# A change to a kernel

A Trainium2 kernel in Tile for eight cores. Each change is traced through the code before it is run; then its result is given, and at the end why.

## The inputs

The reference program's inputs, by name, type and shape, before any split over the cores:

~~~text
x: bfloat16 [8, 512, 32, 32]
L0_conv_Wq: bfloat16 [512, 512]
L0_conv_bq: bfloat16 [512]
L0_conv_Wk: bfloat16 [512, 512]
L0_conv_bk: bfloat16 [512]
L0_conv_Wv: bfloat16 [512, 512]
L0_conv_bv: bfloat16 [512]
L0_conv_Wp: bfloat16 [512, 512]
L0_conv_bp: bfloat16 [512]
L1_conv_g_w: bfloat16 [256, 512]
L1_conv_g_b: bfloat16 [256]
L1_conv_theta_w: bfloat16 [256, 512]
L1_conv_theta_b: bfloat16 [256]
L1_conv_phi_w: bfloat16 [256, 512]
L1_conv_phi_b: bfloat16 [256]
L1_conv_W_w: bfloat16 [512, 256]
L1_conv_W_b: bfloat16 [512]
L1_conv_gamma: bfloat16 [512]
L1_conv_beta: bfloat16 [512]
~~~

## The kernel

This version passes the check below.

~~~python
from contextlib import ExitStack
import concourse.bass as bass
import concourse.tile as tile
from concourse import mybir
from concourse.libnrt import (
    PhysicalAddress,
    get_dma_mask_from_physical,
    logical_to_physical_core_id,
)
from concourse.masks import make_identity
BF = mybir.dt.bfloat16
F32 = mybir.dt.float32
ALU = mybir.AluOpType
ACTF = mybir.ActivationFunctionType
AX = mybir.AxisListType
PE = mybir.EngineType.PE
DVE = mybir.EngineType.DVE
ACT = mybir.EngineType.Activation
POOL = mybir.EngineType.Pool
P = 128
NB = 8
C = 512
N = 1024
HALF = 512
EPS = 1e-5
RZ_LO = 1e-20
RZ_HI = 1e20
M_ALL = NB * N
WARM = 8
def input_shard_spec():
    return {"x": (("core_a", "core_b", "hbm"), None, None, None)}
def kernel(tc, ins, outs):
    nc = tc.nc
    with ExitStack() as ctx:
        _emit(ctx, tc, nc, ins, outs[0])
def _emit(ctx, tc, nc, ins, out):
    cp = ctx.enter_context(tc.tile_pool(name="consts", bufs=1))
    wk = ctx.enter_context(tc.tile_pool(name="work", bufs=2))
    psM = ctx.enter_context(tc.tile_pool(name="psM", bufs=2, space=bass.MemoryType.PSUM))
    psS_ctx = tc.tile_pool(name="psS", bufs=3, space=bass.MemoryType.PSUM)
    psS = psS_ctx.__enter__()
    late_pool = []
    pid = nc.partition_id()
    xin = ins["x"][:].rearrange("b (k p) h w -> p (b k) (h w)", p=P)
    x = cp.tile([P, 4, N], BF, name="x")
    wkT = cp.tile([P, 4, C], BF, name="wkT")
    wqT = cp.tile([P, 4, C], BF, name="wqT")
    wvT = cp.tile([P, 4, C], BF, name="wvT")
    wpT = cp.tile([P, 4, C], BF, name="wpT")
    tpwT = cp.tile([P, 4, C], BF, name="tpwT")
    gwT = cp.tile([P, 4, 256], BF, name="gwT")
    wwT = cp.tile([P, 2, C], BF, name="wwT")
    gwN = cp.tile([P, 2, C], BF, name="gwN")
    def wload(dst, src, lo, hi, base=0):
        nc.sync.dma_start_transpose(out=dst[:, :, base + lo:base + hi], in_=src[lo:hi, :])
    def col(name, key, k, eng):
        t = cp.tile([P, k], BF, name=name + "_b")
        eng.dma_start(out=t[:], in_=ins[key][:].rearrange("(k p) -> p k", p=P))
        return t
    warm = cp.tile([P, HALF], BF, name="warm")
    nc.vector.memset(warm[:], 0.0)
    wload(wkT, ins["L0_conv_Wk"], 0, 128)
    def xload(eng, k, hh):
        eng.dma_start(out=x[:, k:k + 2, hh * HALF:(hh + 1) * HALF], in_=xin[:, k:k + 2, hh * HALF:(hh + 1) * HALF])
    for k, hh in ((0, 0), (2, 0), (0, 1)):
        xload(nc.scalar, k, hh)
    wload(wqT, ins["L0_conv_Wq"], 0, 128)
    xload(nc.sync, 2, 1)
    bv = cp.tile([P, C], BF, name="bv")
    nc.scalar.dma_start(out=bv[:], in_=ins["L0_conv_bv"][:].unsqueeze(0).broadcast_to([P, C]))
    wload(wvT, ins["L0_conv_Wv"], 0, 256)
    wload(wkT, ins["L0_conv_Wk"], 128, 256)
    wload(wqT, ins["L0_conv_Wq"], 128, 256)
    wload(wkT, ins["L0_conv_Wk"], 256, 512)
    wload(wqT, ins["L0_conv_Wq"], 256, 512)
    wload(wvT, ins["L0_conv_Wv"], 256, 512)
    wload(wpT, ins["L0_conv_Wp"], 0, 512)
    wload(tpwT, ins["L1_conv_theta_w"], 0, 256)
    wload(tpwT, ins["L1_conv_phi_w"], 0, 256, base=256)
    wload(gwT, ins["L1_conv_g_w"], 0, 256)
    wload(wwT, ins["L1_conv_W_w"], 0, 512)
    nc.sync.dma_start(out=gwN[:], in_=ins["L1_conv_g_w"][:].rearrange("(k p) c -> p k c", p=P))
    ident = cp.tile([P, P], BF, name="ident")
    make_identity(nc, ident[:])
    bk_b = col("bk", "L0_conv_bk", 4, nc.gpsimd)
    bq_b = col("bq", "L0_conv_bq", 4, nc.gpsimd)
    ones = cp.tile([P, P], BF, name="ones")
    nc.gpsimd.memset(ones[:], 1.0)
    mhalf = cp.tile([P, 1], F32, name="mhalf")
    nc.gpsimd.memset(mhalf[:], -0.5)
    late = [("bp", "L0_conv_bp", 4), ("gb", "L1_conv_g_b", 2), ("wb", "L1_conv_W_b", 4),
            ("gamma", "L1_conv_gamma", 4), ("beta", "L1_conv_beta", 4)]
    late_b = [col(n, k, w, nc.sync) for n, k, w in late]
    tpb = cp.tile([P, C], BF, name="tpb")
    nc.sync.dma_start(out=tpb[:, 0:256], in_=ins["L1_conv_theta_b"][:].unsqueeze(0).broadcast_to([P, 256]))
    nc.sync.dma_start(out=tpb[:, 256:512], in_=ins["L1_conv_phi_b"][:].unsqueeze(0).broadcast_to([P, 256]))
    def cast(name, t):
        f = cp.tile([P, t.shape[1]], F32, name=name)
        nc.vector.tensor_copy(f[:], t[:])
        return f
    K = [cp.tile([P, N], BF, name=f"K{p}") for p in range(4)]
    V = cp.tile([P, 8, 8, 66], BF, name="V")
    nc.gpsimd.memset(V[:, :, :, 64:65], 1.0)
    oT = cp.tile([P, 4, 8, P], BF, name="oT")
    O = [cp.tile([P, 4, HALF], BF, name=f"O{h}") for h in range(2)]
    x1 = [cp.tile([P, 4, HALF], BF, name=f"x1_{h}") for h in range(2)]
    tp = [cp.tile([P, C], BF, name=f"tp{i}") for i in range(8)]
    g = [cp.tile([P, 2, HALF], BF, name=f"g{h}") for h in range(2)]
    rz = cp.tile([P, 8, 8], F32, name="rz")
    z = [cp.tile([P, N], BF, name=f"z{j}") for j in range(4)]
    st = [cp.tile([P, 2, 2], F32, name=f"st{j}") for j in range(4)]
    zall = [cp.tile([P, 7, N], BF, name=f"zall{j}") for j in range(4)]
    stall = [cp.tile([P, 8, 2, 2], F32, name=f"stall{j}") for j in range(4)]
    Q = {}
    E = {}
    AVs = {}
    def mtile():
        return psM.tile([P, 512], F32, name="pm", tag="pm")
    def bank():
        return psS.tile([P, 2, 512], F32, name="s", tag="s")
    turn = [0]
    def tbank():
        turn[0] += 1
        if late_pool and turn[0] % 4:
            return late_pool[0].tile([P, 512], F32, name="t", tag="t", bufs=6)
        return mtile()
    def acc(pm, ops, lo=0, hi=None):
        n = len(ops)
        for k in range(lo, n if hi is None else hi):
            nc.tensor.matmul(pm, lhsT=ops[k][0], rhs=ops[k][1], start=k == 0, stop=k == n - 1)
    def kops(p, h):
        return [(wkT[:, k, p * P:(p + 1) * P], x[:, k, h * HALF:(h + 1) * HALF]) for k in range(4)]
    def e_K(pm, p, h):
        nc.vector.tensor_scalar(out=K[p][:, h * HALF:(h + 1) * HALF], in0=pm,
                                scalar1=bk[:, p:p + 1], scalar2=None, op0=ALU.add)
    def u_K(p, h):
        pm = mtile()
        acc(pm[:], kops(p, h))
        e_K(pm[:], p, h)
    def qops(p, h):
        return [(wqT[:, k, p * P:(p + 1) * P], x[:, k, h * HALF:(h + 1) * HALF]) for k in range(4)]
    def e_Q(pm, p, h):
        Q[(p, h)] = q = wk.tile([P, HALF], BF, name="Q", tag="Q", bufs=3)
        nc.vector.tensor_scalar(out=q[:], in0=pm, scalar1=bq[:, p:p + 1], scalar2=None, op0=ALU.add)
    def u_Q(p, h):
        pm = mtile()
        acc(pm[:], qops(p, h))
        e_Q(pm[:], p, h)
    def vstep(pm, mb, c):
        acc(pm, [(x[:, k, mb * P:(mb + 1) * P], wvT[:, k, c * 256:(c + 1) * 256]) for k in range(4)])
    def e_V(pm, mb, c):
        nc.vector.tensor_tensor(
            out=V[:, mb:mb + 2, 4 * c:4 * c + 4, 0:64], in0=pm.rearrange("p (m h d) -> p m h d", m=2, d=64),
            in1=bv[:, c * 256:(c + 1) * 256].rearrange("p (h d) -> p h d", d=64).unsqueeze(1).broadcast_to([P, 2, 4, 64]),
            op=ALU.add)
    def new_E(p, h):
        E[(p, h)] = wk.tile([P, 8, 2, HALF], BF, name="E", tag="E", bufs=2)
    def qk(p, h, m):
        if m == 0:
            new_E(p, h)
        s = bank()
        q = Q[(p, h)]
        for j in range(2):
            nc.tensor.matmul(s[:, j, :], lhsT=K[p][64 * j:64 * j + 64, m * P:(m + 1) * P],
                             rhs=q[64 * j:64 * j + 64, :], start=True, stop=True)
        return s
    def ex(s, p, h, m):
        nc.scalar.activation(out=E[(p, h)][:, m, :, :], in_=s[:], func=ACTF.Exp, scale=0.125)
    def avv(pm):
        return pm[:, 0:260].rearrange("p (b d) -> p b d", d=65)
    def m_AV(pm, p, h, j, nbs):
        e = E[(p, h)]
        for nb in nbs:
            acc(avv(pm)[:, nb, :], [(e[:, m, j, nb * P:(nb + 1) * P], V[:, m, 2 * p + j, 0:65]) for m in range(8)])
    def e_AV(pm, p, h, j):
        hd = 2 * p + j
        r = rz[:, hd, 4 * h:4 * h + 4]
        nc.vector.reciprocal(out=r, in_=avv(pm)[:, :, 64])
        nc.vector.tensor_tensor(out=oT[:, p, 4 * h:4 * h + 4, j * 64:j * 64 + 64], in0=avv(pm)[:, :, 0:64],
                                in1=r.unsqueeze(2).broadcast_to([P, 4, 64]), op=ALU.mult)
    def u_AV(p, h, j):
        pm = tbank()
        m_AV(pm, p, h, j, range(4))
        e_AV(pm, p, h, j)
    def u_D(p, h):
        nc.sync.dma_start_transpose(out=O[h][:, p, :].rearrange("c (b n) -> c b n", n=P),
                                    in_=oT[:, p, 4 * h:4 * h + 4, :].rearrange("n b c -> n (b c)"))
    def u_T(p, h):
        pm = tbank().bitcast(BF)
        for nb in range(4):
            nc.tensor.transpose(pm[:, nb * P:(nb + 1) * P], oT[:, p, 4 * h + nb, :], ident[:])
        nc.vector.tensor_copy(O[h][:, p, :], pm[:, 0:512])
    def pops(oc, h):
        return [(wpT[:, k, oc * P:(oc + 1) * P], O[h][:, k, :]) for k in range(4)]
    def e_P(pm, oc, h):
        nc.vector.scalar_tensor_tensor(out=x1[h][:, oc, :], in0=pm, scalar=bp[:, oc:oc + 1],
                                       in1=x[:, oc, h * HALF:(h + 1) * HALF], op0=ALU.add, op1=ALU.add)
    def u_P(oc, h):
        pm = tbank()
        acc(pm[:], pops(oc, h))
        e_P(pm[:], oc, h)
    def tops(i):
        h, nb = divmod(i, 4)
        return [(x1[h][:, k, nb * P:(nb + 1) * P], tpwT[:, k, :]) for k in range(4)]
    def e_TP(pm, i):
        nc.vector.tensor_tensor(out=tp[i][:], in0=pm, in1=tpb[:], op=ALU.add)
    def u_TP(i):
        pm = tbank()
        acc(pm[:], tops(i))
        e_TP(pm[:], i)
    def gops(gc, h):
        return [(gwT[:, k, gc * P:(gc + 1) * P], x1[h][:, k, :]) for k in range(4)]
    def e_G(pm, gc, h, act):
        if act:
            nc.scalar.activation(out=g[h][:, gc, :], in_=pm, func=ACTF.Identity, bias=gb[:, gc:gc + 1])
        else:
            nc.vector.tensor_scalar(out=g[h][:, gc, :], in0=pm, scalar1=gb[:, gc:gc + 1], scalar2=None, op0=ALU.add)
    def u_G(gc, h, act=False):
        pm = tbank()
        acc(pm[:], gops(gc, h))
        e_G(pm[:], gc, h, act)
    f = cp.tile([P, 2, 256], BF, name="f")
    okt = cp.tile([P, 64], F32, name="okt")
    cnt = cp.tile([P, 1], F32, name="cnt")
    badp = cp.tile([P, 1], BF, name="badp")
    badc = cp.tile([P, 1], F32, name="badc")
    badall = cp.tile([P, NB], F32, name="badall")
    flag = cp.tile([P, 1], mybir.dt.int32, name="flag")
    a2 = cp.tile([P, 2, C], BF, name="a2")
    A0 = cp.tile([P, 4, P], BF, name="A0")
    wb0 = cp.tile([P, 1], F32, name="wb0")
    def fops(cc):
        return [(tp[i][:, cc * P:(cc + 1) * P], tp[i][:, 256:512]) for i in range(8)]
    def e_f(pm, cc):
        if cc == 0:
            nc.vector.tensor_scalar(out=f[:, cc, :], in0=pm, scalar1=1.0 / N, scalar2=None, op0=ALU.mult)
        else:
            nc.scalar.activation(out=f[:, cc, :], in_=pm, func=ACTF.Copy, scale=1.0 / N)
    def aops(dc, lo, hi):
        return [(f[:, cc, dc * P:(dc + 1) * P], wwT[:, cc, lo:hi]) for cc in range(2)]
    def e_a2(pm, dc, lo, hi):
        if dc == 0:
            nc.vector.tensor_copy(a2[:, dc, lo:hi], pm)
        else:
            nc.scalar.copy(out=a2[:, dc, lo:hi], in_=pm)
    def slow_attention():
        for h in range(2):
            for p in range(4):
                if h == 0:
                    u_K(p, 0)
                    u_K(p, 1)
                u_Q(p, h)
                new_E(p, h)
                q, e = Q[(p, h)], E[(p, h)]
                nc.vector.tensor_scalar(out=q[:], in0=q[:], scalar1=0.125, scalar2=None, op0=ALU.mult)
                for j in range(2):
                    lo, hi = 64 * j, 64 * j + 64
                    for nb in range(4):
                        s = [tbank() for _ in range(2)]
                        nm = wk.tile([P, 2], F32, name="nm", tag="nm")
                        for c in range(2):
                            nc.tensor.matmul(s[c][:], lhsT=q[lo:hi, nb * P:(nb + 1) * P],
                                             rhs=K[p][lo:hi, c * HALF:(c + 1) * HALF], start=True, stop=True)
                            nc.vector.tensor_reduce(out=nm[:, c:c + 1], in_=s[c][:], axis=AX.X, op=ALU.max, negate=True)
                        nc.vector.tensor_tensor(out=nm[:, 0:1], in0=nm[:, 0:1], in1=nm[:, 1:2], op=ALU.min)
                        en = z[nb]
                        for c in range(2):
                            nc.scalar.activation(out=en[:, c * HALF:(c + 1) * HALF], in_=s[c][:], func=ACTF.Exp,
                                                 bias=nm[:, 0:1])
                        pt = tbank().bitcast(BF)
                        for m in range(8):
                            nc.tensor.transpose(pt[:, m * P:(m + 1) * P], en[:, m * P:(m + 1) * P], ident[:])
                        nc.scalar.copy(out=e[:, :, j, nb * P:(nb + 1) * P],
                                       in_=pt[:, 0:1024].rearrange("p (m n) -> p m n", n=P))
                u_AV(p, h, 0)
                u_AV(p, h, 1)
                u_T(p, h)
    def part(opsf, ids, hi):
        pms = []
        for i in ids:
            o = opsf(i)
            pm = tbank()[:, 0:o[0][1].shape[-1]]
            acc(pm, o, 0, hi)
            pms.append(pm)
        return pms
    def rest(opsf, evac, ids, pms, lo):
        for pm, i in zip(pms, ids):
            acc(pm, opsf(i), lo)
            evac(pm, i)
    zpm = []
    def flag_check():
        rzf = rz[:].rearrange("p a b -> p (a b)")
        nc.vector.tensor_scalar(out=okt[:], in0=rzf, scalar1=RZ_LO, scalar2=None, op0=ALU.is_ge)
        nc.vector.scalar_tensor_tensor(out=okt[:], in0=rzf, scalar=RZ_HI, in1=okt[:], op0=ALU.is_le, op1=ALU.mult,
                                       accum_out=cnt[:])
        nc.vector.tensor_scalar(out=badp[:], in0=cnt[:], scalar1=64.0, scalar2=None, op0=ALU.is_lt)
    def flag_sum():
        pm = tbank()
        nc.tensor.matmul(pm[:, 0:1], lhsT=ones[:], rhs=badp[:], start=True, stop=True)
        nc.vector.tensor_copy(badc[:], pm[:, 0:1])
    def tail(first):
        p1, eP1 = (lambda oc: pops(oc, 1)), (lambda pm, oc: e_P(pm, oc, 1))
        if first:
            pa = part(p1, (0, 1), 3)
            u_T(3, 1)
            flag_check()
            pa += part(p1, (2, 3), 3)
            rest(p1, eP1, range(4), pa, 3)
        else:
            for oc in range(4):
                for h in range(2):
                    u_P(oc, h)
            for i in range(4):
                u_TP(i)
        pa = part(tops, (4, 5), 3)
        rest(tops, e_TP, (4, 5), pa, 3)
        u_TP(6)
        u_TP(7)
        if first:
            flag_sum()
        for cc in range(2):
            pm = part(fops, (cc,), 8)[0]
            e_f(pm, cc)
        zpm[:] = [tbank() for _ in range(2)]
        for h in range(2):
            nc.tensor.matmul(zpm[h][:], lhsT=ident[:], rhs=x1[h][:, 0, :], start=True, stop=False)
        for dc in range(2):
            pm = part(lambda d: aops(d, 0, P), (dc,), 2)[0]
            e_a2(pm, dc, 0, P)
        gpm = tbank()
        acc(gpm[:], gops(0, 0), 0, 2)
        for i in range(2):
            pm = tbank()
            for k in range(2):
                acc(pm[:, k * P:(k + 1) * P],
                    [(gwN[:, dc, (2 * i + k) * P:(2 * i + k + 1) * P], a2[:, dc, 0:P]) for dc in range(2)])
            src = pm[:, 0:2 * P].rearrange("p (k c) -> p k c", k=2)
            if i == 0:
                nc.vector.tensor_copy(A0[:, 0:2, :], src)
            else:
                nc.scalar.copy(out=A0[:, 2:4, :], in_=src)
        pm = tbank()
        acc(pm[:, 0:1], [(a2[:, dc, 0:P], late_b[1][:, dc:dc + 1]) for dc in range(2)])
        nc.vector.tensor_tensor(out=wb0[:], in0=pm[:, 0:1], in1=wb[:, 0:1], op=ALU.add)
        acc(gpm[:], gops(0, 0), 2)
        e_G(gpm[:], 0, 0, True)
    def a2_rest():
        for dc in range(2):
            pm = tbank()[:, 0:C - P]
            acc(pm, aops(dc, P, C))
            e_a2(pm, dc, P, C)
    def zstage(js):
        for j in js:
            if j == 1:
                a2_rest()
                u_G(1, 0, act=True)
                u_G(0, 1, act=True)
                u_G(1, 1, act=True)
            if j == 0:
                pms, bias = zpm, wb0[:]
            else:
                pms, bias = [tbank() for _ in range(2)], wb[:, j:j + 1]
                for h in range(2):
                    nc.tensor.matmul(pms[h][:], lhsT=ident[:], rhs=x1[h][:, j, :], start=True, stop=False)
            for h in range(2):
                pm = pms[h][:]
                if j == 0:
                    ops = [(A0[:, k, :], x1[h][:, k, :]) for k in range(4)]
                else:
                    ops = [(a2[:, dc, j * P:(j + 1) * P], g[h][:, dc, :]) for dc in range(2)]
                for i, (l, r) in enumerate(ops):
                    nc.tensor.matmul(pm, lhsT=l, rhs=r, start=False, stop=i == len(ops) - 1)
                zs = z[j][:, h * HALF:(h + 1) * HALF]
                sq = wk.tile([P, HALF], BF, name="sq", tag="sq")
                if j == 0 and h == 1:
                    nc.vector.tensor_scalar(out=zs, in0=pm, scalar1=bias, scalar2=0.0, op0=ALU.add,
                                            op1=ALU.add, accum_out=st[j][:, 0, h:h + 1])
                    nc.vector.scalar_tensor_tensor(out=sq[:], in0=zs, scalar=1.0, in1=zs, op0=ALU.mult, op1=ALU.mult,
                                                   accum_out=st[j][:, 1, h:h + 1])
                else:
                    nc.scalar.activation(out=zs, in_=pm, func=ACTF.Identity, bias=bias,
                                         accum_out=st[j][:, 0, h:h + 1])
                    nc.scalar.activation(out=sq[:], in_=pm, func=ACTF.Square, bias=bias,
                                         accum_out=st[j][:, 1, h:h + 1])
    def split(ops, evac, cost):
        box = []
        def one():
            box.append(mtile())
            acc(box[0][:, 0:ops()[0][1].shape[-1]], ops(), 0, 2)
        def two():
            o = ops()
            pm = box[0][:, 0:o[0][1].shape[-1]]
            acc(pm, o, 2)
            evac(pm)
        return [(cost / 2, one), (cost / 2, two)]
    def av1(p, h, j, last):
        box = []
        def one():
            box.append(mtile())
            m_AV(box[0], p, h, j, (0, 1))
        def two():
            m_AV(box[0], p, h, j, (2, 3))
            e_AV(box[0], p, h, j)
            if last:
                u_D(p, h)
        return [(0.58, one), (0.58, two)]
    def av_(p, h):
        return av1(p, h, 0, False) + av1(p, h, 1, True)
    def Us(ops, evac):
        return split(ops, evac, 1.05)
    def UK_(p, h):
        return Us(lambda: kops(p, h), lambda pm: e_K(pm, p, h))
    def UQ_(p, h):
        return Us(lambda: qops(p, h), lambda pm: e_Q(pm, p, h))
    def UP(oc, h):
        return Us(lambda: pops(oc, h), lambda pm: e_P(pm, oc, h))
    def UTP(i):
        return Us(lambda: tops(i), lambda pm: e_TP(pm, i))
    def UV(mb, c):
        box = []
        def one():
            box.append(mtile())
            vstep(box[0][:, 0:256], mb, c)
        def two():
            vstep(box[0][:, 256:512], mb + 1, c)
            e_V(box[0][:], mb, c)
        return [(0.53, one), (0.53, two)]
    VA = [UV(mb, 0) for mb in (0, 2, 4, 6)]
    VB = [UV(mb, 1) for mb in (0, 2, 4, 6)]
    memo = {}
    def once(fn):
        def get(*a):
            if (fn, a) not in memo:
                memo[(fn, a)] = fn(*a)
            return memo[(fn, a)]
        return get
    av, UK, UQ = once(av_), once(UK_), once(UQ_)
    fill = {
        0: UK(1, 0) + UK(1, 1) + UQ(1, 0) + VA[0] + VA[1] + VA[2] + VA[3],
        1: UK(2, 0) + UK(2, 1) + UQ(2, 0) + VB[0] + av(0, 0),
        2: UK(3, 0) + UK(3, 1) + UQ(3, 0) + VB[1] + VB[2] + av(1, 0),
        3: VB[3] + UQ(0, 1) + av(2, 0),
        4: UQ(1, 1) + av(3, 0) + UQ(2, 1),
        5: UQ(3, 1) + av(0, 1) + UP(0, 0) + UP(1, 0),
        6: UP(2, 0) + UP(3, 0) + av(1, 1) + UTP(0) + UTP(1),
        7: UTP(2) + av(2, 1),
    }
    units = []
    for kk in range(8):
        total = sum(c for c, _ in fill[kk])
        at = 0.0
        for c, u in fill[kk]:
            at += c
            units.append((8 * kk + 8.0 * at / total - 0.01, u))
    units += [(64, lambda: u_TP(3))]
    with tc.manual_schedule(engines={PE, DVE, ACT}):
        wps = bank()
        for i in range(WARM):
            nc.tensor.matmul(wps[:, i % 2, :], lhsT=warm[:, 0:P], rhs=warm[:], start=True, stop=True)
        bk = cast("bk", bk_b)
        bq = cast("bq", bq_b)
        u_K(0, 0)
        u_Q(0, 0)
        u_K(0, 1)
        done = 0
        cast_late = False
        for t0 in range(0, 64, 3):
            ts = [(t // 8 % 4, t // 32, t % 8) for t in range(t0, min(t0 + 3, 64))]
            ss = [qk(*t) for t in ts]
            for s, t in zip(ss, ts):
                ex(s, *t)
            if t0 >= 15 and not cast_late:
                cast_late = True
                bp, gb, wb, gamma, beta = [cast(n, t) for (n, _, _), t in zip(late, late_b)]
                nc.vector.tensor_scalar(out=gamma[:], in0=gamma[:], scalar1=float(M_ALL) ** 0.5, scalar2=None,
                                        op0=ALU.mult)
            while done < len(units) and units[done][0] <= min(t0 + 3, 64):
                units[done][1]()
                done += 1
        psS_ctx.__exit__(None, None, None)
        late_pool.append(ctx.enter_context(tc.tile_pool(name="psT", bufs=1, space=bass.MemoryType.PSUM)))
        u_AV(3, 1, 0)
        u_AV(3, 1, 1)
        tail(True)
        zstage((0, 1, 2, 3))
    gate = cp.tile([P, 3], BF, name="gate")
    nc.gpsimd.tensor_copy(gate[:], O[1][:, 0:3, HALF - 1])
    near = (1, 2, 3)
    engines = {}
    p0 = logical_to_physical_core_id(0, 0)
    for r in range(1, NB):
        engines[r] = get_dma_mask_from_physical(logical_to_physical_core_id(r, 0), p0).bit_count()
    def exchange(first):
        shared = [t[:] for t in zall] + [t[:, 0:7] for t in stall] + ([badall[:]] if first else [])
        with tc.collective(replica_groups=[list(range(NB))], shared_outs=shared, sems=14 if first else 13) as cc:
            s_st, s_a, s_b, s_loc = cc.sems[0:4], cc.sems[4:8], cc.sems[8:12], cc.sems[12]
            if first:
                cc.remote_dma_broadcast_einops(badall[:].unsqueeze(2), badc[:], remote_sem=cc.sems[13],
                                               repeat="R p f -> S p R f")
            for arm in tc.SwitchCoreId([POOL], n=128):
                me = int(arm) % 128
                r = arm.logical % 8
                dst = logical_to_physical_core_id(arm.logical - r, arm.node_id_4)
                pa = PhysicalAddress.from_phys(dst, node_id=arm.node_id_4)
                if r == 0:
                    cc.wait_entry_barrier(synchronizes=shared)
                    continue
                mask = get_dma_mask_from_physical(me, dst)
                to = dict(pid=pa.pnc, routing_id=pa.rid, dma_engine_mask=mask, local_sem=s_loc)
                for j in range(4):
                    cc.remote_dma(stall[j][:, r - 1], st[j][:], remote_sem=s_st[j], **to)
                    cc.remote_dma(zall[j][:, r - 1, :], z[j][:], remote_sem=(s_a if r in near else s_b)[j], **to)
                cc.wait_inc(s_loc, 8 * mask.bit_count(), acquire_for_writing=[t[:] for t in st + z],
                            block_collective=True)
            n_st = sum(engines.values())
            n_a = sum(engines[r] for r in near)
            n_b = n_st - n_a
            if first:
                cc.wait_inc(cc.sems[13], 16, acquire=[badall[:]])
                nc.vector.tensor_reduce(out=flag[:], in_=badall[:], axis=AX.X, op=ALU.max)
            with tc.If(pid == 0):
                ov = out[:].rearrange("b (k p) h w -> k p b (h w)", p=P)
                with tc.manual_schedule(engines={DVE, POOL}):
                    for j in range(4):
                        nc.vector.tensor_copy(stall[j][:, 7], st[j][:])
                        cc.wait_inc(s_st[j], n_st, acquire=[stall[j][:, 0:7]])
                        tot = wk.tile([P, 2], F32, name="tot", tag="tot")
                        nc.vector.tensor_reduce(out=tot[:], in_=stall[j][:].rearrange("p r s h -> p s r h"),
                                                axis=AX.XY, op=ALU.add)
                        var = wk.tile([P, 1], F32, name="var", tag="var")
                        nc.vector.scalar_tensor_tensor(out=var[:], in0=tot[:, 0:1], scalar=1.0 / M_ALL, in1=tot[:, 0:1],
                                                       op0=ALU.mult, op1=ALU.mult)
                        nc.vector.scalar_tensor_tensor(out=var[:], in0=tot[:, 1:2], scalar=M_ALL * EPS, in1=var[:],
                                                       op0=ALU.add, op1=ALU.subtract)
                        rstd = wk.tile([P, 1], F32, name="rstd", tag="rstd")
                        nc.gpsimd.tensor_tensor(out=rstd[:], in0=var[:], in1=mhalf[:], op=ALU.pow)
                        mg = wk.tile([P, 1], F32, name="mg", tag="mg")
                        nc.vector.scalar_tensor_tensor(out=mg[:], in0=tot[:, 0:1], scalar=1.0 / M_ALL,
                                                       in1=gamma[:, j:j + 1], op0=ALU.mult, op1=ALU.mult)
                        sc = wk.tile([P, 2], F32, name="sc", tag="sc")
                        nc.vector.tensor_tensor(out=sc[:, 0:1], in0=rstd[:], in1=gamma[:, j:j + 1], op=ALU.mult)
                        nc.vector.scalar_tensor_tensor(out=sc[:, 1:2], in0=rstd[:], scalar=mg[:],
                                                       in1=beta[:, j:j + 1], op0=ALU.mult, op1=ALU.subtract)
                        for b in range(NB):
                            if b == 1:
                                cc.wait_inc(s_a[j], n_a, acquire=[zall[j][:, 0:3, :]])
                            if b == 4:
                                cc.wait_inc(s_b[j], n_b, acquire=[zall[j][:, 3:7, :]])
                            src = z[j][:] if b == 0 else zall[j][:, b - 1, :]
                            dst = K[j][:] if b == 0 else src
                            w = HALF if j == 0 and b == 0 else N
                            for lo in range(0, N, w):
                                nc.vector.tensor_scalar(out=dst[:, lo:lo + w], in0=src[:, lo:lo + w], scalar1=sc[:, 0:1],
                                                        scalar2=sc[:, 1:2], op0=ALU.mult, op1=ALU.subtract)
                                (nc.sync if first else nc.gpsimd).dma_start(out=ov[j, :, b, lo:lo + w],
                                                                            in_=dst[:, lo:lo + w])
    exchange(True)
    bad = nc.values_load(flag[0:1, 0:1], engines=[PE, DVE, ACT, POOL])
    with tc.If(bad):
        with tc.manual_schedule(engines={PE, DVE, ACT}):
            slow_attention()
            tail(False)
            zstage((0, 1, 2, 3))
        exchange(False)
~~~

## The check

Each version is built for the chip and then run in the instruction-level simulator with its race detector on. The run must end, and the outputs must be finite and agree with the reference within bounds. A version can fail by a data race, a semaphore race, a deadlock, NaN or inf, wrong values, a read of memory that it has not written, or a refusal by the build. The simulator fills memory that was never written with NaN and refuses most reads of bytes that still belong to an earlier tile. Tile gives a tile its slot at its first write; tiles of one tag take their slots in the order in which the code first writes them, while other ready work may be reordered; a deadlock over slots is found when the kernel is built. The race detector takes semaphore waits and drains, with what follows from them, as order. Queue order serves between TensorE's matmuls and transposes, except in the row-tile case below; on another engine it does not order a compute instruction's write after an earlier compute instruction's read, whatever the distance. It also counts as data races, when nothing orders them, two engines on one PSUM bank and 32-partition quadrant, reads included; two matmuls from different row tiles of one tiling mode into one bank and quadrant; and two Pool instructions in which different Q7 cores both read or both write the same 16 partitions, the cores being counted from each operand's start partition. A wait on an engine's compute instruction covers its earlier compute instructions. Most reads of SBUF or PSUM bytes last written under another tensor's name are refused, padding included.

## Change 1, to the kernel above

~~~diff
--- before.py
+++ after.py
@@ -48,7 +48,6 @@
     wvT = cp.tile([P, 4, C], BF, name="wvT")
     wpT = cp.tile([P, 4, C], BF, name="wpT")
     tpwT = cp.tile([P, 4, C], BF, name="tpwT")
-    gwT = cp.tile([P, 4, 256], BF, name="gwT")
     wwT = cp.tile([P, 2, C], BF, name="wwT")
     gwN = cp.tile([P, 2, C], BF, name="gwN")
     def wload(dst, src, lo, hi, base=0):
@@ -77,7 +76,6 @@
     wload(wpT, ins["L0_conv_Wp"], 0, 512)
     wload(tpwT, ins["L1_conv_theta_w"], 0, 256)
     wload(tpwT, ins["L1_conv_phi_w"], 0, 256, base=256)
-    wload(gwT, ins["L1_conv_g_w"], 0, 256)
     wload(wwT, ins["L1_conv_W_w"], 0, 512)
     nc.sync.dma_start(out=gwN[:], in_=ins["L1_conv_g_w"][:].rearrange("(k p) c -> p k c", p=P))
     ident = cp.tile([P, P], BF, name="ident")
@@ -105,12 +103,11 @@
     O = [cp.tile([P, 4, HALF], BF, name=f"O{h}") for h in range(2)]
     x1 = [cp.tile([P, 4, HALF], BF, name=f"x1_{h}") for h in range(2)]
     tp = [cp.tile([P, C], BF, name=f"tp{i}") for i in range(8)]
-    g = [cp.tile([P, 2, HALF], BF, name=f"g{h}") for h in range(2)]
     rz = cp.tile([P, 8, 8], F32, name="rz")
     z = [cp.tile([P, N], BF, name=f"z{j}") for j in range(4)]
-    st = [cp.tile([P, 2, 2], F32, name=f"st{j}") for j in range(4)]
+    st = [cp.tile([P, 12 if j == 0 else 4], F32, name=f"st{j}") for j in range(4)]
     zall = [cp.tile([P, 7, N], BF, name=f"zall{j}") for j in range(4)]
-    stall = [cp.tile([P, 8, 2, 2], F32, name=f"stall{j}") for j in range(4)]
+    stall = [cp.tile([P, 8, 12 if j == 0 else 4], F32, name=f"stall{j}") for j in range(4)]
     Q = {}
     E = {}
     AVs = {}
@@ -208,17 +205,6 @@
         pm = tbank()
         acc(pm[:], tops(i))
         e_TP(pm[:], i)
-    def gops(gc, h):
-        return [(gwT[:, k, gc * P:(gc + 1) * P], x1[h][:, k, :]) for k in range(4)]
-    def e_G(pm, gc, h, act):
-        if act:
-            nc.scalar.activation(out=g[h][:, gc, :], in_=pm, func=ACTF.Identity, bias=gb[:, gc:gc + 1])
-        else:
-            nc.vector.tensor_scalar(out=g[h][:, gc, :], in0=pm, scalar1=gb[:, gc:gc + 1], scalar2=None, op0=ALU.add)
-    def u_G(gc, h, act=False):
-        pm = tbank()
-        acc(pm[:], gops(gc, h))
-        e_G(pm[:], gc, h, act)
     f = cp.tile([P, 2, 256], BF, name="f")
     okt = cp.tile([P, 64], F32, name="okt")
     cnt = cp.tile([P, 1], F32, name="cnt")
@@ -227,8 +213,8 @@
     badall = cp.tile([P, NB], F32, name="badall")
     flag = cp.tile([P, 1], mybir.dt.int32, name="flag")
     a2 = cp.tile([P, 2, C], BF, name="a2")
-    A0 = cp.tile([P, 4, P], BF, name="A0")
-    wb0 = cp.tile([P, 1], F32, name="wb0")
+    A = [cp.tile([P, 4, P], BF, name=f"A{j}") for j in range(4)]
+    wbz = cp.tile([P, 4], F32, name="wbz")
     def fops(cc):
         return [(tp[i][:, cc * P:(cc + 1) * P], tp[i][:, 256:512]) for i in range(8)]
     def e_f(pm, cc):
@@ -287,7 +273,7 @@
         for pm, i in zip(pms, ids):
             acc(pm, opsf(i), lo)
             evac(pm, i)
-    zpm = []
+    zpm = {}
     def flag_check():
         rzf = rz[:].rearrange("p a b -> p (a b)")
         nc.vector.tensor_scalar(out=okt[:], in0=rzf, scalar1=RZ_LO, scalar2=None, op0=ALU.is_ge)
@@ -321,67 +307,64 @@
         for cc in range(2):
             pm = part(fops, (cc,), 8)[0]
             e_f(pm, cc)
-        zpm[:] = [tbank() for _ in range(2)]
+        ident_z(0)
+        a2_part(0, P)
+        ident_z(1)
+        A_part(0)
+        a2_part(P, 2 * P)
+        z_part(0)
+        A_part(1)
+        a2_part(2 * P, C)
+        z_part(1)
+        A_part(2)
+        ident_z(2)
+        A_part(3)
+        ident_z(3)
+        z_part(2)
+        z_part(3)
+    def ident_z(j):
+        zpm[j] = [tbank() for _ in range(2)]
         for h in range(2):
-            nc.tensor.matmul(zpm[h][:], lhsT=ident[:], rhs=x1[h][:, 0, :], start=True, stop=False)
+            nc.tensor.matmul(zpm[j][h][:], lhsT=ident[:], rhs=x1[h][:, j, :], start=True, stop=False)
+    def a2_part(lo, hi):
         for dc in range(2):
-            pm = part(lambda d: aops(d, 0, P), (dc,), 2)[0]
-            e_a2(pm, dc, 0, P)
-        gpm = tbank()
-        acc(gpm[:], gops(0, 0), 0, 2)
+            pm = tbank()[:, 0:hi - lo]
+            acc(pm, aops(dc, lo, hi))
+            e_a2(pm, dc, lo, hi)
+    def A_part(j):
+        js = slice(j * P, (j + 1) * P)
         for i in range(2):
             pm = tbank()
             for k in range(2):
                 acc(pm[:, k * P:(k + 1) * P],
-                    [(gwN[:, dc, (2 * i + k) * P:(2 * i + k + 1) * P], a2[:, dc, 0:P]) for dc in range(2)])
+                    [(gwN[:, dc, (2 * i + k) * P:(2 * i + k + 1) * P], a2[:, dc, js]) for dc in range(2)])
             src = pm[:, 0:2 * P].rearrange("p (k c) -> p k c", k=2)
-            if i == 0:
-                nc.vector.tensor_copy(A0[:, 0:2, :], src)
-            else:
-                nc.scalar.copy(out=A0[:, 2:4, :], in_=src)
-        pm = tbank()
-        acc(pm[:, 0:1], [(a2[:, dc, 0:P], late_b[1][:, dc:dc + 1]) for dc in range(2)])
-        nc.vector.tensor_tensor(out=wb0[:], in0=pm[:, 0:1], in1=wb[:, 0:1], op=ALU.add)
-        acc(gpm[:], gops(0, 0), 2)
-        e_G(gpm[:], 0, 0, True)
-    def a2_rest():
-        for dc in range(2):
-            pm = tbank()[:, 0:C - P]
-            acc(pm, aops(dc, P, C))
-            e_a2(pm, dc, P, C)
-    def zstage(js):
-        for j in js:
-            if j == 1:
-                a2_rest()
-                u_G(1, 0, act=True)
-                u_G(0, 1, act=True)
-                u_G(1, 1, act=True)
+            if i == 0 and j < 3:
+                nc.vector.tensor_copy(A[j][:, 0:2, :], src)
+                continue
+            if i == 1:
+                acc(pm[:, 2 * P:2 * P + 1], [(a2[:, dc, js], late_b[1][:, dc:dc + 1]) for dc in range(2)])
+            nc.scalar.copy(out=A[j][:, 2 * i:2 * i + 2, :], in_=src)
+            if i == 1:
+                nc.scalar.activation(out=wbz[:, j:j + 1], in_=pm[:, 2 * P:2 * P + 1], func=ACTF.Identity,
+                                     bias=wb[:, j:j + 1])
+    def z_part(j):
+        bias = wbz[:, j:j + 1]
+        for h in range(2):
+            pm = zpm[j][h][:]
+            for k in range(4):
+                nc.tensor.matmul(pm, lhsT=A[j][:, k, :], rhs=x1[h][:, k, :], start=False, stop=k == 3)
+            zs = z[j][:, h * HALF:(h + 1) * HALF]
             if j == 0:
-                pms, bias = zpm, wb0[:]
-            else:
-                pms, bias = [tbank() for _ in range(2)], wb[:, j:j + 1]
-                for h in range(2):
-                    nc.tensor.matmul(pms[h][:], lhsT=ident[:], rhs=x1[h][:, j, :], start=True, stop=False)
-            for h in range(2):
-                pm = pms[h][:]
-                if j == 0:
-                    ops = [(A0[:, k, :], x1[h][:, k, :]) for k in range(4)]
-                else:
-                    ops = [(a2[:, dc, j * P:(j + 1) * P], g[h][:, dc, :]) for dc in range(2)]
-                for i, (l, r) in enumerate(ops):
-                    nc.tensor.matmul(pm, lhsT=l, rhs=r, start=False, stop=i == len(ops) - 1)
-                zs = z[j][:, h * HALF:(h + 1) * HALF]
-                sq = wk.tile([P, HALF], BF, name="sq", tag="sq")
-                if j == 0 and h == 1:
-                    nc.vector.tensor_scalar(out=zs, in0=pm, scalar1=bias, scalar2=0.0, op0=ALU.add,
-                                            op1=ALU.add, accum_out=st[j][:, 0, h:h + 1])
-                    nc.vector.scalar_tensor_tensor(out=sq[:], in0=zs, scalar=1.0, in1=zs, op0=ALU.mult, op1=ALU.mult,
-                                                   accum_out=st[j][:, 1, h:h + 1])
-                else:
-                    nc.scalar.activation(out=zs, in_=pm, func=ACTF.Identity, bias=bias,
-                                         accum_out=st[j][:, 0, h:h + 1])
-                    nc.scalar.activation(out=sq[:], in_=pm, func=ACTF.Square, bias=bias,
-                                         accum_out=st[j][:, 1, h:h + 1])
+                nc.vector.bn_stats(out=st[0][:, 6 * h:6 * h + 6], in_=pm)
+                nc.scalar.activation(out=zs, in_=pm, func=ACTF.Identity, bias=bias)
+                continue
+            sq = wk.tile([P, HALF], BF, name="sq", tag="sq")
+            nc.scalar.activation(out=zs, in_=pm, func=ACTF.Identity, bias=bias, accum_out=st[j][:, h:h + 1])
+            nc.scalar.activation(out=sq[:], in_=pm, func=ACTF.Square, bias=bias, accum_out=st[j][:, 2 + h:3 + h])
+        if j == 0:
+            means = st[0][:].rearrange("p (g s) -> p g s", s=3)[:, :, 1]
+            nc.vector.tensor_scalar(out=means, in0=means, scalar1=bias, scalar2=None, op0=ALU.add)
     def split(ops, evac, cost):
         box = []
         def one():
@@ -472,7 +455,7 @@
             if t0 >= 15 and not cast_late:
                 cast_late = True
                 bp, gb, wb, gamma, beta = [cast(n, t) for (n, _, _), t in zip(late, late_b)]
-                nc.vector.tensor_scalar(out=gamma[:], in0=gamma[:], scalar1=float(M_ALL) ** 0.5, scalar2=None,
+                nc.vector.tensor_scalar(out=gamma[:, 1:4], in0=gamma[:, 1:4], scalar1=float(M_ALL) ** 0.5, scalar2=None,
                                         op0=ALU.mult)
             while done < len(units) and units[done][0] <= min(t0 + 3, 64):
                 units[done][1]()
@@ -482,7 +465,6 @@
         u_AV(3, 1, 0)
         u_AV(3, 1, 1)
         tail(True)
-        zstage((0, 1, 2, 3))
     gate = cp.tile([P, 3], BF, name="gate")
     nc.gpsimd.tensor_copy(gate[:], O[1][:, 0:3, HALF - 1])
     near = (1, 2, 3)
@@ -523,19 +505,28 @@
                 with tc.manual_schedule(engines={DVE, POOL}):
                     for j in range(4):
                         nc.vector.tensor_copy(stall[j][:, 7], st[j][:])
+                        if j == 0:
+                            m2 = stall[0][:, 7, 2:3]
+                            nc.vector.tensor_scalar(out=m2, in0=m2, scalar1=M_ALL * EPS, scalar2=None, op0=ALU.add)
                         cc.wait_inc(s_st[j], n_st, acquire=[stall[j][:, 0:7]])
                         tot = wk.tile([P, 2], F32, name="tot", tag="tot")
-                        nc.vector.tensor_reduce(out=tot[:], in_=stall[j][:].rearrange("p r s h -> p s r h"),
-                                                axis=AX.XY, op=ALU.add)
-                        var = wk.tile([P, 1], F32, name="var", tag="var")
-                        nc.vector.scalar_tensor_tensor(out=var[:], in0=tot[:, 0:1], scalar=1.0 / M_ALL, in1=tot[:, 0:1],
-                                                       op0=ALU.mult, op1=ALU.mult)
-                        nc.vector.scalar_tensor_tensor(out=var[:], in0=tot[:, 1:2], scalar=M_ALL * EPS, in1=var[:],
-                                                       op0=ALU.add, op1=ALU.subtract)
                         rstd = wk.tile([P, 1], F32, name="rstd", tag="rstd")
-                        nc.gpsimd.tensor_tensor(out=rstd[:], in0=var[:], in1=mhalf[:], op=ALU.pow)
+                        if j == 0:
+                            nc.vector.bn_aggr(out=tot[:], in_=stall[j][:].rearrange("p r s -> p (r s)"))
+                            mean, var = 1.0, tot[:, 1:2]
+                        else:
+                            nc.vector.tensor_reduce(out=tot[:], in_=stall[j][:].rearrange("p r (s h) -> p s r h", h=2),
+                                                    axis=AX.XY, op=ALU.add)
+                            mean = 1.0 / M_ALL
+                            v = wk.tile([P, 1], F32, name="var", tag="var")
+                            nc.vector.scalar_tensor_tensor(out=v[:], in0=tot[:, 0:1], scalar=1.0 / M_ALL,
+                                                           in1=tot[:, 0:1], op0=ALU.mult, op1=ALU.mult)
+                            nc.vector.scalar_tensor_tensor(out=v[:], in0=tot[:, 1:2], scalar=M_ALL * EPS, in1=v[:],
+                                                           op0=ALU.add, op1=ALU.subtract)
+                            var = v[:]
+                        nc.gpsimd.tensor_tensor(out=rstd[:], in0=var, in1=mhalf[:], op=ALU.pow)
                         mg = wk.tile([P, 1], F32, name="mg", tag="mg")
-                        nc.vector.scalar_tensor_tensor(out=mg[:], in0=tot[:, 0:1], scalar=1.0 / M_ALL,
+                        nc.vector.scalar_tensor_tensor(out=mg[:], in0=tot[:, 0:1], scalar=mean,
                                                        in1=gamma[:, j:j + 1], op0=ALU.mult, op1=ALU.mult)
                         sc = wk.tile([P, 2], F32, name="sc", tag="sc")
                         nc.vector.tensor_tensor(out=sc[:, 0:1], in0=rstd[:], in1=gamma[:, j:j + 1], op=ALU.mult)
@@ -560,5 +551,4 @@
         with tc.manual_schedule(engines={PE, DVE, ACT}):
             slow_attention()
             tail(False)
-            zstage((0, 1, 2, 3))
         exchange(False)
~~~

### Trace

1. The diff, hunk by hunk.
 - `gwT`, its transpose load, `g`, `gops`, `e_G` and `u_G` go.
 - `st[0]` becomes [P,12] and the others [P,4]; `stall[0]` becomes [P,8,12] and the others [P,8,4].
 - `A0` and `wb0` become four `A[j]` tiles and `wbz` [P,4]. `zpm` becomes a dict.
 - The end of `tail` is replaced by a sequence of `ident_z`, `a2_part`, `A_part` and `z_part`. These take PSUM from `tbank()`, that is tag "t" (6 slots) or tag "pm" (2 slots).
 - `z_part(0)` uses `bn_stats` on VectorE.
 - The `gamma` scaling covers columns 1:4 only.
 - Both `zstage` calls go.
 - `exchange` aggregates j = 0 with `bn_aggr`. Semaphores and counts are unchanged.

2. Removed names. Does anything still read `gwT`, `g`, `wb0`, `A0` or `zstage`? `tail` ends with `z_part`, and both callers drop `zstage`. `gb` is still made in the `cast_late` list and is simply unread. `late_b[1]` remains the bias operand, written by its own DMA. Nothing dangles.

3. Statistics of j = 0. `bn_stats(out=st[0][:, 6 * h:6 * h + 6], in_=pm)` over 512 fp32 columns fills 6 values for each h, so 12 in all. Viewed with s=3 there are four groups, and index 1 is treated as the mean and index 2 as the sum of squared deviations. The bias missing from `pm` is added to the four means, which leaves the deviations alone. On core 0, `M_ALL * EPS` is added to one deviation term, so after division by 8192 the variance is larger by EPS. `gamma[:, 0:1]` is unscaled, matching `rstd` without the factor 1/sqrt(M_ALL), and `mean` is 1.0. The algebra agrees. The Trainium skill does not give the layout of the 6 values, but the code uses it consistently.

4. Statistics of j = 1..3. `accum_out` goes to columns h and 2+h. The reduction views "(s h)" with h=2, so s = 0 holds the sums and s = 1 the squares. The old formula follows with scaled gamma. The shapes [P,4] into `stall[j][:, r - 1]` match. This place is right.

5. PSUM sharing in `z_part(0)`: VectorE reads `pm` by `bn_stats` and ScalarE reads the same bank by `activation`. The Trainium skill's page on PSUM counts even two reads from one bank and quadrant as a collision. Tile's bank tracking within one tensor orders the pair, so this closes.

6. The bias column in `A_part`: at i == 1 the bank holds groups in columns 0:128, 128:256 and 256:257, each finished before the next starts. A `start` clears bits, not data, as the PSUM page states, so the earlier columns keep their sums. ScalarE then reads columns 0:256 and column 256 in turn. For i = 0 and j < 3 the copy goes to VectorE on its own tile. Sound.

7. Slots. `zpm[j]` tiles are now held over several other allocations. Can some `tbank()` need a slot that only a later instruction frees? The selector is `if late_pool and turn[0] % 4`, so each turn divisible by 4 goes to `mtile()`, with `psM` at `bufs=2`.
 The count up to `tail`: the fill units built by `split`, `av1` and `UV` call `mtile()` directly and leave `turn` alone. `units += [(64, lambda: u_TP(3))]` runs in the trip t0 = 63, where min(66, 64) = 64. That is turn 1, from `mtile()` because `late_pool` is empty. Then `u_AV(3,1,0)` is turn 2 and `u_AV(3,1,1)` turn 3.

8. Turns in `tail(True)`, unchanged part.
 - `part(p1, (0, 1), 3)`: 4 (pm), 5.
 - `u_T(3, 1)`: 6.
 - `part(p1, (2, 3), 3)`: 7, 8 (pm). `rest` evacuates all four.
 - `part(tops, (4, 5), 3)`: 9, 10.
 - `u_TP(6)`: 11; `u_TP(7)`: 12 (pm), evacuated.
 - `flag_sum`: 13.
 - the two `fops` tiles: 14, 15.
 No pm tile is held longer than its evacuation here.

9. Turns in the new part.
 - `ident_z(0)`: 16 (pm), 17 (t). Both are written at once by the identity matmul.
 - `a2_part(0, P)`: 18, 19 (t).
 - `ident_z(1)`: 20 (pm), 21 (t). The pm slot of turn 12 is free, so 20 takes it. Both pm slots now hold `zpm[0][0]` and `zpm[1][0]`.
 - `A_part(0)`: 22, 23 (t).
 - `a2_part(P, 2 * P)`, dc = 0: turn 24, 24 % 4 = 0, so pm. It needs a third pm slot.

10. What frees one? `zpm[0][0]` is last read in `z_part(0)` by `bn_stats` and `activation`, after four accumulating matmuls into it. `zpm[1][0]` ends in `z_part(1)`. Both calls stand after `a2_part(P, 2 * P)`.
 Could the scheduler pull `z_part(0)` forward? It depends on `A[0]`, `wbz`, `x1` and the identity matmuls into `zpm[0]`, so data would permit it. But the code runs inside `with tc.manual_schedule(engines={PE, DVE, ACT})`, which keeps the written order on exactly the engines concerned. TensorE's first matmul into turn 24 must be placed before the matmuls of `z_part(0)`, while its slot waits for the readers of those matmuls. The cycle closes on TensorE itself.

11. Cross-check against the earlier code with the same count: `zpm` at 16 (pm), 17; `a2` 18, 19; `gpm` 20 (pm); 21, 22, 23; then turn 24 (pm) falls in `a2_rest` at j == 1, after `gpm` is evacuated and j = 0 has read `zpm`. There the slots were free, so the count does not contradict the passing version.

12. Tag "t" at the same point: 17 and 21 are held, 22 and 23 are transient, so 6 slots suffice. The shortage is only in `psM`.

13. Weighing: the statistics, bank reads and names close. The pm shortage at turn 24 depends on no timing, and a deadlock over slots is found when the kernel is built, before any simulated access. The forecast is a deadlock at the first matmul of `a2_part(P, 2 * P)`, waiting for a slot held by `zpm[0][0]` and `zpm[1][0]`.

Verdict before the run: it deadlocks (chance of passing: 4 in 100).

### Result

The version deadlocked.

~~~text
concourse.bass_interp.DeadlockException: Deadlock detected!
Tile pm_1421 (needed by I-1422, InstMatmult from kernel.py::127) is waiting for a slot of tag 'pm' (without tag= or offset=, a tile's tag is its name) of pool 'psM' (bufs=2); all of that tag's slots are held by pm_1390, pm_1402.
If the tiles on a line above must be live at the same time, raise bufs= for their tag or give some of them another tag.
Core 0, ins I-1423, InstMatmult from kernel.py::127 deadlocked waiting for instruction I-1422, InstMatmult from kernel.py::127 to start in instruction I-1423
Core 0, ins I-1424, InstTensorCopy from kernel.py::229 deadlocked waiting for instruction I-1423, InstMatmult from kernel.py::127 to complete in instruction I-1424
Core 0, ins I-1426, InstMatmult from kernel.py::127 deadlocked waiting for instruction I-1423, InstMatmult from kernel.py::127 to start in instruction I-1426
Core 0, ins I-1428, InstTensorCopy from kernel.py::231 deadlocked waiting for instruction I-1427, InstMatmult from kernel.py::127 to complete in instruction I-1428
Core 0, ins I-1429, InstMatmult from kernel.py::356 deadlocked waiting for instruction I-1427, InstMatmult from kernel.py::127 to start in instruction I-1429
Core 0, ins I-1430, InstMatmult from kernel.py::356 deadlocked waiting for instruction I-1429, InstMatmult from kernel.py::356 to start in instruction I-1430
Core 0, ins I-1431, InstMatmult from kernel.py::356 deadlocked waiting for instruction I-1430, InstMatmult from kernel.py::356 to start in instruction I-1431
Core 0, ins I-1433, InstBNStats from kernel.py::359 deadlocked waiting for instruction I-1432, InstMatmult from /opt
~~~

## Trying a fix

Steps 9 and 10 found this fault. `pm_1421`, needed by I-1422 at line 127, is turn 24; `pm_1390` and `pm_1402` are `zpm[0][0]` and `zpm[1][0]`, which fill both slots of `psM`. The repair must keep tiles that outlive other allocations out of tag "pm"; `ident_z` is the one place that makes them.

~~~diff
--- before.py
+++ after.py
@@ -324,5 +324,5 @@
         z_part(3)
     def ident_z(j):
-        zpm[j] = [tbank() for _ in range(2)]
+        zpm[j] = [late_pool[0].tile([P, 512], F32, name="t", tag="t", bufs=6) for _ in range(2)]
         for h in range(2):
             nc.tensor.matmul(zpm[j][h][:], lhsT=ident[:], rhs=x1[h][:, j, :], start=True, stop=False)
~~~

At most two pairs of `zpm` tiles are open at once, 0 with 1 and then 2 with 3. They hold four of the six "t" slots, and the other two serve tiles evacuated before the next is taken. From the first `ident_z` on, tag "pm" then holds short-lived tiles only, in `tail(False)` too. The bank total stays 8. The risk left is a fault the deadlock hid, such as the layout that `bn_stats` and `bn_aggr` share or a rounding bound; the algebra agrees, so a pass is likely. Chance of passing: 85 in 100.

The patched version passed the check.

The pass bears out that the slots suffice and shows no second fault behind the deadlock; within the check's bounds it also bears out the use of `bn_stats` and `bn_aggr`. The patched version was not run on a chip. The patch cures the fault for the check and keeps the whole change. It leaves the short-lived tiles two "t" slots beside the two pm slots while two `zpm` pairs are open. One sentence before the run was too wide: `ident_z` is not the one place that makes tiles which outlive other allocations. In `tail(True)` the pm tile of turn 4 is held over turns 5 to 8, and turn 8 takes the other pm slot. These two need no change, since `rest` evacuates both before turn 12 takes the next pm tile.

## Why change 1 failed

The rule that decides the case is that a tile needs a slot of its tag at its first write. Where every release of that tag depends on instructions that `manual_schedule` puts behind this write, the order closes on itself. Here the readers on VectorE and ScalarE wait for the matmuls of `z_part`, which stand behind the write on TensorE. It comes from the check's text and from `psM` with `bufs=2`. Before the change only one `zpm` pair was open, and both pm tiles had been read before `a2_rest` took another.

On a chip. The build stops while the instructions are being ordered, so no program exists and nothing reaches a chip.

The trace in hindsight. The forecast of a deadlock was right, and steps 9 and 10 decided it.

Step 11 also holds: the passing kernel met turn 24 in `a2_rest`, after the j == 0 readers of `zpm` and after `e_G` on `gpm`.

Step 3 rested on the field order of `bn_stats`, and step 5 on Tile's bank tracking. The failing build stopped before either was tested. The patched version leaves those lines as they are and passes, so the simulator's values and its race detector agree with both steps.

To carry over. When a change to a manually ordered section holds tiles across further allocations of their tag, count the live tiles of that tag at each new one; where a chooser rotates tags, number its calls first. A slot must be free, or its release must not depend on anything ordered behind the new tile's first write.
